# A change to a kernel

A Trainium2 kernel in raw Bass. Each change is traced through the code before it is run; then its result is given, and at the end why.

## The inputs

From the reference program:

~~~python
kernel_name = 'mk_sandwich_d1_jaxref_r4_f5bb2b'
~~~

The reference program's inputs, by name, type and shape:

~~~text
L0_attn_x: float32 [8, 512, 256]
L0_attn_Wqk_t: float32 [256, 256]
L0_attn_Wv_t: float32 [256, 256]
L0_attn_Wo_t: float32 [256, 256]
L0_attn_tau_t: float32 [16, 1, 1]
L0_attn_Wqk_c: float32 [256, 256]
L0_attn_Wv_c: float32 [256, 256]
L0_attn_Wo_c: float32 [256, 256]
L0_attn_tau_c: float32 [8, 1, 1]
L0_attn_ln1_w: float32 [256]
L0_attn_ln1_b: float32 [256]
L0_attn_ln2_w: float32 [256]
L0_attn_ln2_b: float32 [256]
L0_attn_gamma1: float32 [256]
L0_attn_gamma2: float32 [256]
L0_ffn_w_router: float32 [256, 8]
L0_ffn_w1: float32 [8, 256, 1024]
L0_ffn_b1: float32 [8, 1024]
L0_ffn_w2: float32 [8, 1024, 256]
L0_ffn_b2: float32 [8, 256]
~~~

## The kernel

This version passes the check below. Parts that the changes do not touch are left out, as marked.

~~~python
# ... lines 1 to 4 stand in the diff
from concourse import mybir
B, N, D = 8, 512, 256
H, DH = 16, 16
CH, CDH = 8, 32
NE, HID = 8, 1024
EPS = 1e-5
P = 128
C = N // P
KC = D // P
TOK = B * N
SUB = 256
HALVES = SUB // P
SUBTILES = (2 * TOK + NE * (SUB - 1)) // SUB
PAIRS = 2 * TOK // (2 * SUB)
SINGLES = SUBTILES - 2 * PAIRS
NUNITS = PAIRS + SINGLES
BLOCKS = HALVES * SUBTILES
STEPS_E = TOK // SUB
VE = 2 * NE
ROW = D + 4
W1ROW = (D + 1) * HID // P
W2ROW = HID * D // P + D
GROUPS = H // 4
SETS = 2 * GROUPS
UNITS = 4 * SETS
KA = 102
# ... lines 31 to 36 stand in the diff
                      ("iota8", 4 * NE), ("region", 4 * NE), ("token", B * C), ("steps", NE * STEPS_E),
                      ("before", VE * VE), ("regions", VE), ("expert_steps", VE), ("unit", SUBTILES),
# ... lines 39 to 45 left out
for _name, _width in [("gamma1", D), ("gamma2", D), ("tau_t", H), ("tau_c", 2), ("ln1_w", KC), ("ln1_b", KC),
# ... lines 47 to 55 left out
def schedule(eng, own):
    do = dict.fromkeys(STEPS + ["att", "att_end", "drain"], lambda *_: None)
    do.update(own)
    def body(b, par, att=True, early=False, pre=False, post=False, late=False, first=False):
# ... lines 60 to 71 left out
    body(0, 0, early=True, pre=True, first=True)
    body(1, 1, early=True, pre=True, post=True)
    with eng.Fori(0, B // 2 - 2) as lap:
        b = 2 * lap + 2
        body(b, 0, early=True, pre=True, post=True, late=True)
# ... lines 77 to 82 left out
def at_least(eng, sem, value):
    if not isinstance(value, int) or value > 0:
        eng.wait_ge(sem, value)
def wait_alone(eng, sem, value, spare):
    eng.wait_ge(sem, value)
    eng.sem_inc(spare, 1)
class Chain:
    def __init__(self, eng, sem, per):
        self.eng, self.sem, self.per, self.n, self.b = eng, sem, per, 0, 0
    def did(self, ins):
        ins.then_inc(self.sem, 1)
        self.n += 1
    def at(self, b):
        assert self.n in (0, self.per), (self.n, self.per)
        self.b, self.n = b, 0
    def wait(self, spare=None):
        self.eng.wait_ge(self.sem, self.b * self.per + self.n)
        if spare is not None:
            self.eng.sem_inc(spare, 1)
def program(nc, x, weights, vecs, consts, experts1, experts2, out):
    f32, bf16, i32, u32 = mybir.dt.float32, mybir.dt.bfloat16, mybir.dt.int32, mybir.dt.uint32
# ... lines 104 to 111 stand in the diff
    with outer:
        def make(ctx):
            return (lambda n, s, d: ctx.enter_context(nc.sbuf_tensor(n, s, d)),
                    lambda n, s, d: ctx.enter_context(nc.psum_tensor(n, s, d)),
                    lambda n: ctx.enter_context(nc.semaphore(n)))
        sb, _, sem = make(outer)
        alone = sem("alone")
        X = sb("X", [P, B * C, D], f32)
        KT = sb("KT", [P, NCONST], f32)
        COUNT = sb("COUNT", [P, C + 1, NE], f32)
        RI = sb("RI", [P, SUBTILES, HALVES], i32)
        WI = sb("WI", [P, NUNITS], i32)
        OK = sb("OK", [P, SUBTILES, HALVES], f32)
        DUMP = sb("DUMP", [P, SUBTILES, HALVES], f32)
        FE = sb("FE", [P, SUBTILES], f32)
# ... lines 127 to 129 left out
        def rsqrt(v, chain, out_ap, var, y, t):
            chain.did(v.tensor_scalar(y.bitcast(i32), var.bitcast(i32), -0.5, 1597463007.0, ALU.mult, ALU.add))
            chain.wait()
            for n in range(3):
                chain.did(v.tensor_tensor(t, y, y, ALU.mult))
                chain.wait()
                chain.did(v.scalar_tensor_tensor(t, t, -0.5, var, ALU.mult, ALU.mult))
# ... lines 137 to 143 stand in the diff
            chain.wait(alone)
# ... lines 145 to 154 stand in the diff
            W = sb("W", [P, 6, KC, D], f32)
            wqk, wv, wo, wqkc, wvt, woc = range(6)
# ... lines 157 to 160 left out
            MV = sb("MV", [P, C, 2], f32)
            SM = sb("SM", [P, 4, 2, C], f32)
            Z1 = sb("Z1", [P, C, D], f32)
            XT = sb("XT", [P, KC, N], f32)
            QF = sb("QF", [P, KC, N], f32)
            QR = sb("QR", [P, KC, N], f32)
            QP = sb("QP", [P, KC, 3, N], bf16)
            SQ = sb("SQ", [P, KC, N], f32)
            NF = sb("NF", [H, 2, N], f32)
            NP = sb("NP", [H, 3, N], bf16)
            OPA = sb("OPA", [KA, 2, 8 * N], bf16)
            OPB = sb("OPB", [KA, 2, 8 * N], bf16)
            VA = sb("VA", [P, 2, C, H, 32], f32)
# ... lines 174 to 178 left out
            ST2 = sb("ST2", [P, C, 6], f32)
            MV2 = sb("MV2", [P, C, 2], f32)
            SM2 = sb("SM2", [P, 6, C], f32)
            X1 = sb("X1", [P, C, D], f32)
# ... lines 183 to 188 left out
            AT = sb("AT", [P, 2, P], f32)
# ... lines 190 to 192 left out
            ZERO = sb("ZERO", [P, C * ROW], f32)
# ... lines 194 to 211 left out
            x_loaded, v_loaded, w_loaded, x_rest = sem("x_loaded"), sem("v_loaded"), sem("w_loaded"), sem("x_rest")
            setup_done, setup_pool, early_links = sem("setup_done"), sem("setup_pool"), sem("early_links")
            pre_links, post_links = sem("pre_links"), sem("post_links")
            z1_ready, rs_ready = sem("z1_ready"), sem("rs_ready")
# ... lines 216 to 219 left out
            q_written = sem("q_written")
# ... lines 221 to 224 left out
                                                              sem("lx_ready"), sem("at_ready"))
            mb_ready, we_ready, z3_ready, z3t_ready = sem("mb_ready"), sem("we_ready"), sem("z3_ready"), sem("z3t_ready")
# ... lines 227 to 233 stand in the diff
            @block.sync
            def _(sp):
                xv = x.rearrange("(b p c) e -> b p c e", p=P, c=C)
                sp.dma_start(X[:, 0:C, :], xv[0]).then_inc(x_loaded, 16)
                sp.dma_start(VV[:, :], vecs).then_inc(v_loaded, 16)
                sp.dma_start(KT[:, :], consts).then_inc(v_loaded, 16)
# ... lines 240 to 265 stand in the diff
                    if pos == 0:
                        load(b, 1)
                do = {"att": att}
                def clear(b, par):
                    at_least(sp, rows_free, b + 1)
                    sp.dma_start(rows.rearrange("(e b p r) f -> b p e (r f)", e=NE, b=B, p=P)[ds(b, 1)]
                                 .rearrange("a p e f -> (a p) e f"),
                                 ZERO[:, :].unsqueeze(1).to_broadcast([P, NE, C * ROW])).then_inc(rows_clear, 16)
# ... lines 274 to 280 left out
                schedule(sp, do)
            @block.gpsimd
# ... lines 283 to 296 stand in the diff
                        pool.wait_ge(qf_ready, KC * b + m + 1)
                        g.tensor_tensor(SQ[:, m, :], QF[:, m, :], QF[:, m, :], ALU.mult).then_inc(sq_ready, 1)
                    return step
                do["qk0"], do["qk1"] = qk(0), qk(1)
                def residual(b, par):
                    at_least(pool, z3_ready, b)
                    mus, rss = SM2[:, 4, :], SM2[:, 5, :]
                    pool.wait_ge(rs_ready, b + 1)
                    g.tensor_copy(mus, MU[:, ds(C * b, C)]).then_inc(x1_links, 1)
                    g.tensor_copy(rss, RS[:, ds(C * b, C)]).then_inc(x1_links, 1)
# ... lines 307 to 310 left out
                    g.tensor_tensor(X1[:, :, :], X1[:, :, :], rss.unsqueeze(2).to_broadcast([P, C, D]), ALU.mult
                                    ).then_inc(x1_ready, 1)
                do["residual"] = residual
                def prefix(b, par):
                    pool.wait_ge(rows_clear, 16 * (b + 1))
                    wait_alone(pool, slot_ready, b + 1, alone)
                    for c in range(C):
                        for k in range(2):
                            g.indirect_dma_start(out=rows, out_offset=IND(ap=SLOT[:, k, c:c + 1], axis=0),
                                                 in_=PAY[:, c, :], in_offset=None).then_inc(sent, 16)
# ... lines 321 to 332 stand in the diff
                def takep(b, j):
                    act.wait_ge(post_full, POST_USES * b + j + 1)
                    return PB[:, j % 2, :]
                def affine(dst, src, w, bias):
                    return a.activation(dst, src, ACT.Identity, scale=w, bias=bias)
# ... lines 338 to 343 left out
                def qk(m):
                    def step(b, par):
# ... lines 346 to 352 stand in the diff
                do["qk0"], do["qk1"] = qk(0), qk(1)
                def vv(i):
# ... lines 355 to 360 stand in the diff
                do["v0"], do["v1"] = vv(0), vv(1)
                def ontok(b, par):
                    for m in range(KC):
                        a.copy(OTN[:, m, :], takep(b, 4 + m)).then_inc(post_free[m], 1)
# ... lines 365 to 375 left out
                def mixc(b, par):
                    a.copy(MB[:, :, :], takep(b, 14).rearrange("p (k e) -> p k e", k=2)).then_inc(post_free[0], 1)
                do["mix"] = mixc
                def weff(b, par):
                    a.copy(WE[:, :, :], takep(b, 15).rearrange("p (k e) -> p k e", k=2)).then_inc(post_free[1], 1)
                do["weff"] = weff
                def z3t(b, par):
                    for k in range(KC):
                        a.copy(Z3T[:, k, :], takep(b, 18 + k)).then_inc(post_free[k], 1)
# ... lines 385 to 398 left out
                def evacuate(b, g):
# ... lines 400 to 402 left out
                    a.copy(OT[:, g, :], PO[:, :]).then_inc(po_read, 1)
# ... lines 404 to 423 left out
            def _(dve):
# ... lines 425 to 427 left out
                def scales():
                    dve.wait_ge(v_loaded, 32)
                    dve.wait_ge(w_loaded, 16)
                    v.tensor_scalar_mul(vec("tau_t"), vec("tau_t"), 2.0 / math.sqrt(DH))
                    v.tensor_scalar_mul(vec("tau_c"), vec("tau_c"), 2.0 / math.sqrt(N))
                    for k in range(KC):
                        v.tensor_tensor(W[:, wo, k, :], W[:, wo, k, :], vec("gamma1"), ALU.mult)
# ... lines 435 to 442 stand in the diff
                    dve.wait_ge(pre_full, PRE_USES * b + j + 1)
                def takep(b, j):
                    dve.wait_ge(post_full, POST_USES * b + j + 1)
                    return PB[:, j % 2, :]
                def xs(b, c, n=1):
                    return X[:, ds(C * b + c, n), :]
                do = {}
                def norm1(b, par):
                    early.at(b)
                    if isinstance(b, int) and b == 0:
# ... lines 453 to 459 stand in the diff
                    early.wait(alone)
                    for c in range(C):
# ... lines 462 to 471 stand in the diff
                                            ALU.subtract, ALU.mult)
                    i.then_inc(z1_ready, 1)
                    v.tensor_copy(RS[:, ds(C * b, C)], r[:, 0, :]).then_inc(rs_ready, 1)
                    if isinstance(b, int) and b == 0:
                        scales()
                do["norm1"] = norm1
                def qk(m):
                    def step(b, par):
# ... lines 480 to 486 left out
                        v.tensor_tensor(QP[:, m, 2, :], QR[:, m, :], QP[:, m, 1, :], ALU.subtract).then_inc(qp_ready, 1)
                    return step
                do["qk0"], do["qk1"] = qk(0), qk(1)
                def sq(b, par):
                    take(b, 4)
                    v.tensor_copy(NF[:, 0, :], PA[0:H, :]).then_inc(pre_free, 1)
# ... lines 493 to 499 left out
                    v.tensor_tensor(NP[:, 2, :], NF[:, 1, :], NP[:, 1, :], ALU.subtract).then_inc(np_ready, 1)
                do["sq"] = sq
                def untok(half):
                    def step(b, par):
                        if half == 0:
                            post.at(b)
                        for c in (2 * half, 2 * half + 1):
                            ps = takep(b, c).rearrange("p (h e) -> p h e", e=32)
                            post.did(v.reciprocal(REC[:, c, :], ps[:, :, DH]))
                            post.wait()
                            v.tensor_tensor(ON[:, c, :].rearrange("p (h e) -> p h e", e=DH), ps[:, :, 0:DH],
# ... lines 511 to 519 stand in the diff
                    dve.sem_inc(alone, 1)
                    for i in range(2):
                        v.tensor_tensor(X1[:, 2 * i:2 * i + 2, :], takep(b, 6 + i).rearrange("p (c e) -> p c e", c=2),
# ... lines 523 to 529 stand in the diff
                do["proj"] = proj
                def gram(b, par):
                    v.tensor_copy(GS[:, :, :], takep(b, 12)[:, 0:2 * P].rearrange("p (k e) -> p k e", k=2)).then_inc(post_free[0], 1)
                    emptied(dve, b, 12)
                    v.tensor_tensor(DG[:, :, :], GS[:, :, :], const("ident").unsqueeze(1).to_broadcast([P, 2, P]),
                                    ALU.mult).then_inc(dg_ready, 1)
# ... lines 536 to 553 left out
                def mixc(b, par):
# ... lines 555 to 560 left out
                    for q in range(4):
                        r = slice(CDH * q, CDH * q + CDH)
                        i = v.tensor_copy(AT[r, :, r], LX[r, :, :])
                    i.then_inc(at_ready, 1)
                do["mix"] = mixc
                def chan(b, par):
                    for i in range(2):
                        v.tensor_tensor(X1[:, 2 * i:2 * i + 2, :], takep(b, 16 + i).rearrange("p (c e) -> p c e", c=2),
# ... lines 569 to 581 stand in the diff
                    i.then_inc(z3_ready, 1)
                do["chan"] = chan
                def bc(ap):
                    return ap.unsqueeze(2).to_broadcast([P, C, NE])
                def logits(b, par):
                    post.b = b
                    ps = takep(b, 20)[:, 0:C * NE].rearrange("p (c e) -> p c e", e=NE)
                    post.did(v.reduce_max(R4[:, 0, :], ps, AX.X))
                    post.wait()
                    v.tensor_tensor(LG[:, :, :], ps, bc(R4[:, 0, :]), ALU.subtract).then_inc(post_free[0], 1)
# ... lines 592 to 600 left out
                    post.wait(alone)
                    for c in range(C):
                        post.did(v.max(TOP[:, c, :], PR[:, c, :]))
                    post.wait(alone)
# ... lines 605 to 615 left out
                    v.tensor_tensor(OH[:, 2, :, :], OH[:, 0, :, :], OH[:, 1, :, :], ALU.add).then_inc(oh_ready, 1)
                do["logits"] = logits
                def prefix(b, par):
# ... lines 619 to 633 left out
                    post.did(v.reduce_sum(SF[:, :, :], RK[:, 1:3, :, :], AX.X))
# ... lines 635 to 639 left out
                fill_tables(nc, dve, table_links, COUNT, const, free, (RI, WI, OK, DUMP, FE))
            @block.tensor
            def _(pe):
# ... lines 643 to 649 stand in the diff
                def givep(b, j):
                    pe.wait_ge(post_free[j % 2], BANK * b + j // 2 + 1)
# ... lines 652 to 692 left out
                def xt(k):
                    def step(b, par):
                        pe.wait_ge(z1_ready, b + 1)
# ... lines 696 to 699 left out
                    return step
                do["xt0"], do["xt1"] = xt(0), xt(1)
# ... lines 702 to 707 stand in the diff
                    return step
                do["qk0"], do["qk1"] = qk(0), qk(1)
                def sq(b, par):
                    ps = give(b, 4)
                    for m in range(KC):
                        pe.wait_ge(sq_ready, KC * b + m + 1)
                        i = t.matmul(ps[0:H, :], const("indicator")[:, H * m:H * m + H], SQ[:, m, :], start=(m == 0), stop=(m == KC - 1))
# ... lines 715 to 755 left out
                def proj(b, par):
                    if isinstance(b, int) and b == 0:
                        pe.wait_ge(setup_done, 1)
                    emptied(pe, b, 4)
                    emptied(pe, b, 5)
                    rows_times(b, 6, OTN, lambda k: W[:, wo, k, :])
# ... lines 762 to 809 left out
                def chan(b, par):
                    emptied(pe, b, 15)
                    rows_times(b, 16, X2T, lambda k: WE[:, k, :])
# ... lines 813 to 831 left out
                def prefix(b, par):
# ... lines 833 to 836 left out
                    t.matmul(ps[:, C * NE:2 * C * NE], const("ones"), sel, start=True, stop=True).then_inc(post_full, 1)
# ... lines 838 to 851 left out
def fill_tables(nc, dve, table_links, COUNT, const, free, tables):
    v, ALU, AX = nc.vector, mybir.AluOpType, mybir.AxisListType
    RI, WI, OK, DUMP, FE = tables
# ... lines 855 to 911 left out
    first, limit, expert, row = chosen[:, 0, :], chosen[:, 1, :], chosen[:, 2, :], take(S, HALVES)
# ... lines 913 to 927 left out
def stage2(nc, make, tables, const, alone, rows, ys, experts1, experts2):
    f32, f32r, i32 = mybir.dt.float32, mybir.dt.float32r, mybir.dt.int32
    ACT, ALU = mybir.ActivationFunctionType, mybir.AluOpType
    IND = bass.IndirectOffsetOnAxis
    RI, WI, OK, DUMP, FE = tables
    HC = HID // P
    PIECES = 4
    PIECE = KC * HID // PIECES
# ... lines 936 to 939 left out
    assert KC * HID == HC * D
    ctx = ExitStack()
    with ctx:
        sb, pb, sem = make(ctx)
        XG = sb("XG", [P, 2, TB, ROW], f32)
        WG1 = sb("WG1", [P, W1ROW], f32)
        WG2 = sb("WG2", [P, W2ROW], f32)
        B1 = sb("B1", [P, HC], f32)
        BW = sb("BW", [P, TB, D], f32)
        W1P = sb("W1P", [P, 2, KC * HID], f32r)
        W2P = sb("W2P", [P, 2, HC * D], f32r)
        XP = sb("XP", [P, 2, KC, WIDE], f32r)
        HP = sb("HP", [P, 2, HC * WIDE], f32r)
# ... lines 953 to 956 left out
        PT = pb("PT", [P, KC, WIDE], f32)
        PH = pb("PH", [P, BANKS, WIDE], f32)
        PY = pb("PY", [P, TB, D], f32)
        x_gathered = [sem("x_gathered0"), sem("x_gathered1")]
        w1_gathered, w2_gathered = sem("w1_gathered"), sem("w2_gathered")
        y_sent = [sem("y_sent0"), sem("y_sent1")]
        w1_hi, w1_lo, w2_hi, w2_lo = sem("w1_hi"), sem("w1_lo"), sem("w2_hi"), sem("w2_lo")
        b1_ready, g_ready, b2_ready = sem("b1_ready"), sem("g_ready"), sem("b2_ready")
        xt_full, x_hi, x_lo, note_links = sem("xt_full"), sem("x_hi"), sem("x_lo"), sem("note_links")
# ... lines 966 to 968 left out
        block = ctx.enter_context(nc.Block())
        def turn_blocks(t):
            return sum(blocks_of(u) for u in range(t % 2, t + 1, 2))
        def piece(tile, q):
            return tile[:, q * PIECE:(q + 1) * PIECE]
        def region(part, j):
            return HP[:, part, j * WIDE:(j + 1) * WIDE]
        def chunks_per_group(t):
            return HC // groups_of(t)
        def width(t):
            return blocks_of(t) * P
        def chunk_free(t, c):
            return first_group(t) + c // chunks_per_group(t) + 1
        @block.gpsimd
        def _(pool):
            g = nc.gpsimd
            def gather_rows(t):
# ... lines 986 to 988 left out
                for i in range(blocks_of(t)):
                    b = first_block(t) + i
                    g.indirect_dma_start(out=XG[:, t % 2, i, :], out_offset=None, in_=rows,
                                         in_offset=IND(ap=RI[:, b // HALVES, b % HALVES:b % HALVES + 1], axis=0)
                                         ).then_inc(x_gathered[t % 2], 16)
            def gather_first(t):
                if t >= 1:
                    pool.wait_ge(b1_ready, t)
                    pool.wait_ge(w1_lo, PIECES * t)
                g.indirect_dma_start(out=WG1[:, :], out_offset=None, in_=experts1,
                                     in_offset=IND(ap=WI[:, t:t + 1], axis=0)).then_inc(w1_gathered, 16)
            def gather_second(t):
                if t >= 1:
                    pool.wait_ge(b2_ready, t)
                    pool.wait_ge(w2_lo, PIECES * t)
                g.indirect_dma_start(out=WG2[:, :], out_offset=None, in_=experts2,
                                     in_offset=IND(ap=WI[:, t:t + 1], axis=0)).then_inc(w2_gathered, 16)
            def send(t):
                pool.wait_ge(y_ready, first_block(t + 1))
                for i in range(blocks_of(t)):
                    g.indirect_dma_start(out=ys, out_offset=IND(ap=DI[:, t % 2, i:i + 1], axis=0),
                                         in_=Y[:, t % 2, i, :], in_offset=None).then_inc(y_sent[t % 2], 16)
            def weigh_bias(t):
                n = blocks_of(t)
                pool.wait_ge(g_ready, t + 1)
                pool.wait_ge(w2_gathered, 16 * (t + 1))
                g.tensor_tensor(BW[:, 0:n, :], WG2[:, HC * D:].unsqueeze(1).to_broadcast([P, n, D]),
                                G[:, t % 2, 0:n].unsqueeze(2).to_broadcast([P, n, D]), ALU.mult).then_inc(b2_ready, 1)
            gather_first(0)
            gather_rows(0)
            gather_second(0)
            gather_rows(1)
            for t in range(NUNITS):
                if t + 1 < NUNITS:
                    gather_first(t + 1)
                if t >= 1:
                    send(t - 1)
                weigh_bias(t)
                if t + 1 < NUNITS:
                    gather_second(t + 1)
                if t + 2 < NUNITS:
                    gather_rows(t + 2)
            send(NUNITS - 1)
            for r in range(2):
                pool.wait_ge(y_sent[r], 16 * turn_blocks(NUNITS - 1 - (NUNITS - 1 - r) % 2))
        @block.scalar
        def _(act):
            a = nc.scalar
            def prepare(t):
                act.wait_ge(xt_full, t + 1)
                if t >= 1:
                    act.wait_ge(h_full, first_group(t))
                a.copy(XP[:, 0, :, 0:width(t)], PT[:, :, 0:width(t)]).then_inc(x_hi, 1)
                act.wait_ge(w1_gathered, 16 * (t + 1))
                a.copy(B1[:, :], WG1[:, KC * HID:]).then_inc(b1_ready, 1)
                for q in PIECE_ORDER:
                    a.copy(piece(W1P[:, 0, :], q), piece(WG1, q)).then_inc(w1_hi, 1)
                act.wait_ge(w2_gathered, 16 * (t + 1))
                for q in range(PIECES):
                    if t >= 1:
                        act.wait_ge(y_region, chunk_free(t - 1, 2 * q + 1))
                    a.copy(piece(W2P[:, 0, :], q), piece(WG2, q)).then_inc(w2_hi, 1)
            def hidden(t):
                n = chunks_per_group(t)
                act.wait_ge(b1_ready, t + 1)
                for j in range(groups_of(t)):
                    u = first_group(t) + j
                    act.wait_ge(h_full, u + 1)
                    for k in range(n):
                        r = PH[:, u % BANKS, k * width(t):(k + 1) * width(t)]
                        last = a.activation(r, r, ACT.Gelu_apprx_tanh, bias=B1[:, n * j + k:n * j + k + 1])
                    last.then_inc(h_raw, 1)
                    act.wait_ge(h_raw, u + 1)
                    if t >= 1:
                        act.wait_ge(y_region, first_group(t - 1) + j + 1)
                    a.copy(region(0, j), PH[:, u % BANKS, :]).then_inc(h_hi, 1)
            prepare(0)
            for t in range(NUNITS):
                hidden(t)
                if t + 1 < NUNITS:
                    prepare(t + 1)
        @block.vector
        def _(dve):
            v = nc.vector
            notes = Chain(dve, note_links, NOTES)
            def result(t, i):
                if i == 0:
                    dve.wait_ge(y_region, first_group(t + 1))
                    dve.wait_ge(b2_ready, t + 1)
# ... lines 1078 to 1081 left out
            def note(t):
# ... lines 1083 to 1094 left out
                notes.did(v.tensor_tensor(place, other, token, ALU.add))
                notes.wait()
                notes.did(v.tensor_tensor(G[:, r, 0:n], share, w1, ALU.add))
                notes.did(v.tensor_tensor(place, place, valid, ALU.mult))
                notes.wait()
                v.tensor_tensor(DI[:, r, 0:n], place, dump, ALU.add).then_inc(g_ready, 1)
            def prepare(t):
                dve.wait_ge(x_hi, t + 1)
                v.tensor_tensor(XP[:, 1, :, 0:width(t)], PT[:, :, 0:width(t)], XP[:, 0, :, 0:width(t)].bitcast(f32), ALU.subtract
                                ).then_inc(x_lo, 1)
                for n, q in enumerate(PIECE_ORDER):
                    dve.wait_ge(w1_hi, PIECES * t + n + 1)
                    v.tensor_tensor(piece(W1P[:, 1, :], q), piece(WG1, q), piece(W1P[:, 0, :], q).bitcast(f32), ALU.subtract
                                    ).then_inc(w1_lo, 1)
                note(t)
                for q in range(PIECES):
                    dve.wait_ge(w2_hi, PIECES * t + q + 1)
                    v.tensor_tensor(piece(W2P[:, 1, :], q), piece(WG2, q), piece(W2P[:, 0, :], q).bitcast(f32), ALU.subtract
                                    ).then_inc(w2_lo, 1)
            def hidden(t):
                for j in range(groups_of(t)):
                    u = first_group(t) + j
                    dve.wait_ge(h_hi, u + 1)
                    v.tensor_tensor(region(1, j), PH[:, u % BANKS, :], region(0, j).bitcast(f32), ALU.subtract
# ... lines 1119 to 1122 left out
            for t in range(NUNITS):
# ... lines 1124 to 1129 left out
        def _(pe):
            m = nc.tensor
            terms = ((0, 0), (0, 1), (1, 0))
            def first(t):
                n, w = chunks_per_group(t), width(t)
                pe.wait_ge(x_lo, t + 1)
                for j in range(groups_of(t)):
                    u = first_group(t) + j
                    if j == 0:
                        pe.wait_ge(w1_lo, PIECES * t + 2)
                    if n * j == HC // 2:
                        pe.wait_ge(w1_lo, PIECES * t + 4)
# ... lines 1142 to 1159 left out
            def second(t):
# ... lines 1161 to 1163 left out
                for c in range(HC):
# ... lines 1165 to 1167 left out
                    if c % 2 == 0:
                        pe.wait_ge(w2_lo, PIECES * t + c // 2 + 1)
# ... lines 1170 to 1183 left out
def stage3(nc, make, X, rsqrt, ys, out):
# ... lines 1185 to 1187 left out
    CC = 2 * C
    ctx = ExitStack()
    with ctx:
        sb, pb, sem = make(ctx)
        YC = sb("YC", [P, 2, 2, 2, C * D], f32)
        S = sb("S", [P, 2, CC, D], f32)
# ... lines 1194 to 1196 left out
        MV = sb("MVF", [P, CC, 2], f32)
        SM = sb("SMF", [P, 3, CC], f32)
        R = sb("RF3", [P, 2, 2, CC], f32)
        loaded = [[sem(f"y_loaded{slot}_{half}") for half in range(2)] for slot in range(2)]
# ... lines 1201 to 1203 left out
        block = ctx.enter_context(nc.Block())
# ... lines 1205 to 1207 left out
        def _(sp):
            for i in range(STEPS3):
                at_least(sp, summed, 2 * (i - 1))
                for h in range(2):
                    sp.dma_start(YC[:, i % 2, h, :, :], yv[2 * i + h]).then_inc(loaded[i % 2][h], 16)
        @block.gpsimd
        def _(pool):
            for i in range(STEPS3):
                at_least(pool, normed, CC * (i - 1))
                for h in range(2):
                    pool.wait_ge(loaded[i % 2][h], 16 * (i // 2 + 1))
                    y = YC[:, i % 2, h, :, :].rearrange("p k (c e) -> p k c e", c=C)
                    nc.gpsimd.tensor_tensor(S[:, i % 2, C * h:C * h + C, :], y[:, 0], y[:, 1], ALU.add).then_inc(summed, 1)
        @block.vector
        def _(dve):
            v = nc.vector
            chain = Chain(dve, links, 2 * CC + 11)
            var, y, t = (SM[:, n, :] for n in range(3))
            def add(i):
                at_least(dve, stored[i % 2], 32 * (i // 2))
                for h in range(2):
                    dve.wait_ge(normed, CC * i + C * h + C)
                    b = 2 * i + h
                    v.tensor_tensor(O[:, i % 2, C * h:C * h + C, :], T[:, i % 2, C * h:C * h + C, :],
                                    X[:, C * b:C * b + C, :], ALU.add).then_inc(added, 1)
            for i in range(STEPS3):
                chain.at(i)
                for c in range(CC):
                    if c % C == 0:
                        dve.wait_ge(summed, 2 * i + c // C + 1)
                    chain.did(v.bn_stats(ST[:, c, :], S[:, i % 2, c, :]))
                chain.wait()
                for c in range(CC):
                    chain.did(v.bn_aggr(MV[:, c, :], ST[:, c, :]))
                chain.wait()
                chain.did(v.tensor_scalar_add(var, MV[:, :, 1], EPS))
                chain.wait()
                at_least(dve, normed, CC * (i - 1))
                rsqrt(v, chain, R[:, i % 2, 0, :], var, y, t)
                v.scalar_tensor_tensor(R[:, i % 2, 1, :], MV[:, :, 0], -1.0, R[:, i % 2, 0, :], ALU.mult, ALU.mult
                                       ).then_inc(scaled, 1)
                dve.wait_ge(scaled, i + 1)
                if i > 0:
                    add(i - 1)
            add(STEPS3 - 1)
        @block.scalar
        def _(act):
            def store(i):
                for h in range(2):
                    act.wait_ge(added, 2 * i + h + 1)
                    act.dma_start(ov[2 * i + h], O[:, i % 2, C * h:C * h + C, :].rearrange("p c e -> p (c e)")
                                  ).then_inc(stored[i % 2], 16)
            for i in range(STEPS3):
                act.wait_ge(scaled, i + 1)
                at_least(act, added, 2 * (i - 1))
                for c in range(CC):
                    nc.scalar.activation(T[:, i % 2, c, :], S[:, i % 2, c, :], ACT.Identity, scale=R[:, i % 2, 0, c:c + 1],
                                         bias=R[:, i % 2, 1, c:c + 1]).then_inc(normed, 1)
                if i > 0:
                    store(i - 1)
            store(STEPS3 - 1)
            for slot in range(2):
                act.wait_ge(stored[slot], 16 * STEPS3)
# ... lines 1271 to 1330 left out
~~~

## The check

Each version is built for the chip and then run in the instruction-level simulator with its race detector on. The run must end, and the outputs must be finite and agree with the reference within bounds. A version can fail by a data race, a semaphore race, a deadlock, NaN or inf, wrong values, a read of memory that it has not written, or a refusal by the build. The simulator fills memory that was never written with NaN and refuses most reads of bytes that still belong to an earlier tile.

## Change 1, to the kernel above

~~~diff
--- before.py
+++ after.py
@@ -1,4 +1,5 @@
 import math
+import struct
 from contextlib import ExitStack
 import numpy as np
 import concourse.bass as bass
@@ -31,6 +32,7 @@
 PRE_USES, POST_USES = 7, 22
 BANK = POST_USES // 2
 LOADS = 16 * 14
+STORES = 16 * (H + 1)
 CONST = {}
 _at = 0
 for _name, _width in [("ident", P), ("lower", P), ("ones", P), ("neg_half", P), ("indicator", 2 * H),
@@ -104,8 +106,8 @@
     ACT, ALU, AX = mybir.ActivationFunctionType, mybir.AluOpType, mybir.AxisListType
     ds = bass.ds
     IND = bass.IndirectOffsetOnAxis
-    qs = nc.dram_tensor("q_parts", (KC, 3, P, N), bf16, kind="Internal").ap()
-    ns = nc.dram_tensor("norm_parts", (H, 3, N), bf16, kind="Internal").ap()
+    qs = nc.dram_tensor("q_parts", (KC, 3, DH, H // KC, N), bf16, kind="Internal").ap()
+    ns = nc.dram_tensor("norm_parts", (3, H, N), bf16, kind="Internal").ap()
     rows = nc.dram_tensor("expert_rows", (NE * TOK, ROW), f32, kind="Internal").ap()
     ys = nc.dram_tensor("choice_rows", (2 * TOK + SUBTILES * SUB, D), f32, kind="Internal").ap()
     outer = ExitStack()
@@ -137,7 +139,7 @@
                 chain.wait()
                 chain.did(v.scalar_tensor_tensor(out_ap if n == 2 else y, t, 1.5, y, ALU.add, ALU.mult))
                 chain.wait()
-        def stats(v, chain, src, st, mv, var, y, t, r):
+        def stats(v, chain, src, st, mv, var, signal):
             v.sem_inc(alone, 1)
             for c in range(C):
                 chain.did(v.bn_stats(st[:, c, :], src(c)))
@@ -145,10 +147,8 @@
             for c in range(C):
                 chain.did(v.bn_aggr(mv[:, c, :], st[:, c, :]))
             chain.wait()
-            chain.did(v.tensor_scalar_add(var, mv[:, :, 1], EPS))
-            chain.wait()
-            rsqrt(v, chain, r, var, y, t)
-        STATS = 19
+            v.tensor_scalar_add(var, mv[:, :, 1], EPS).then_inc(signal, 1)
+        STATS = 2 * C
         mix = ExitStack()
         with mix:
             sb, pb, sem = make(mix)
@@ -227,7 +227,11 @@
             lg_ready, pr_ready, oh_ready, slot_ready = sem("lg_ready"), sem("pr_ready"), sem("oh_ready"), sem("slot_ready")
             table_links = sem("table_links")
             rows_clear, x1_ready, x1_links = sem("rows_clear"), sem("x1_ready"), sem("x1_links")
+            half_ready = sem("half_ready")
             sent, rows_free = sem("sent"), sem("rows_free")
+            HALF = sb("HALF", [P, 2, C], f32)
+            var1_ready, root1_ready = sem("var1_ready"), sem("root1_ready")
+            var2_ready, root2_ready = sem("var2_ready"), sem("root2_ready")
             def emptied(eng, b, j):
                 eng.wait_ge(post_free[j % 2], BANK * b + j // 2 + 2)
             block = mix.enter_context(nc.Block())
@@ -240,26 +244,27 @@
                 sp.dma_start(W[:, :, :, :], weights.rearrange("p (w k n) -> p w k n", w=6, k=KC)).then_inc(w_loaded, 16)
                 for b in range(1, B):
                     sp.dma_start(X[:, C * b:C * b + C, :], xv[b]).then_inc(x_rest, 16)
-                sp.wait_ge(setup_pool, 4)
                 sp.wait_ge(setup_pool, 6)
                 def store(b, m):
                     wait_alone(sp, qp_ready, KC * b + m + 1, alone)
                     at_least(sp, op_loaded[m], LOADS * b)
-                    sp.dma_start(qs[m].rearrange("x p n -> p x n"), QP[:, m, :, :]).then_inc(q_written, 16)
+                    for h in range(H // KC):
+                        sp.dma_start(qs[m][:, :, h, :].rearrange("x d n -> d x n"), QP[DH * h:DH * h + DH, m, :, :]
+                                     ).then_inc(q_written, 16)
                 def store_norms(b):
                     at_least(sp, np_ready, b + 1)
-                    sp.dma_start(ns, NP[:, :, :]).then_inc(q_written, 16)
+                    sp.dma_start(ns.rearrange("x h n -> h x n"), NP[:, :, :]).then_inc(q_written, 16)
                 def load(b, m):
-                    wait_alone(sp, q_written, 48 * (b + 1), alone)
+                    wait_alone(sp, q_written, STORES * (b + 1), alone)
                     at_least(sp, s_full, UNITS * b - UNITS // 2 * (1 - m))
                     v = qs[m]
-                    src = [v[k].rearrange("(h d) n -> d h n", d=DH) for k in range(3)]
+                    src = [v[k] for k in range(3)]
                     a, o = OPA[:, m, :].rearrange("p (h n) -> p h n", h=8), OPB[:, m, :].rearrange("p (h n) -> p h n", h=8)
                     order_a, order_b = (0, 1, 2, 0, 1, 0), (0, 0, 0, 1, 1, 2)
                     for k in range(6):
                         sp.dma_start(a[DH * k:DH * k + DH], src[order_a[k]]).then_inc(op_loaded[m], 16)
                         sp.dma_start(o[DH * k:DH * k + DH], src[order_b[k]]).then_inc(op_loaded[m], 16)
-                    nv = ns[8 * m:8 * m + 8].rearrange("h x n -> x h n")
+                    nv = ns[:, 8 * m:8 * m + 8, :]
                     sp.dma_start(a[6 * DH:6 * DH + 3], nv).then_inc(op_loaded[m], 16)
                     sp.dma_start(o[6 * DH + 3:6 * DH + 6], nv).then_inc(op_loaded[m], 16)
                 def att(b, par, pos, first):
@@ -283,14 +288,18 @@
             def _(pool):
                 g = nc.gpsimd
                 pool.sem_inc(rows_free, 1)
+                two_ones = struct.unpack("<f", struct.pack("<I", 0x3F803F80))[0]
+                g.memset(OPA[6 * DH:KA, :, :].bitcast(f32), two_ones).then_inc(setup_pool, 1)
+                pool.wait_ge(z1_ready, 1)
+                pool.wait_ge(setup_pool, 1)
+                g.memset(OPB[6 * DH:KA, :, :].bitcast(f32), two_ones).then_inc(setup_pool, 1)
+                pool.wait_ge(setup_pool, 2)
                 g.memset(VA[:, :, :, :, :], 1.0).then_inc(setup_pool, 1)
                 g.memset(AT[:, :, :], 0.0).then_inc(setup_pool, 1)
                 g.memset(ZERO[:, :], 0.0).then_inc(setup_pool, 1)
                 g.memset(COUNT[:, :, :], 0.0).then_inc(setup_pool, 1)
-                pool.wait_ge(setup_pool, 4)
-                g.memset(OPA[6 * DH:KA, :, :], 1.0).then_inc(setup_pool, 1)
-                pool.wait_ge(setup_pool, 5)
-                g.memset(OPB[6 * DH:KA, :, :], 1.0).then_inc(setup_pool, 1)
+                g.memset(HALF[:, :, :], -0.5).then_inc(half_ready, 1)
+                pool.wait_ge(half_ready, 1)
                 do = {}
                 def qk(m):
                     def step(b, par):
@@ -321,12 +330,27 @@
                     pool.wait_ge(sent, 16 * 2 * C * (b + 1))
                     pool.sem_inc(rows_free, 1)
                 do["prefix"] = prefix
+                def norm1(b, par):
+                    if isinstance(b, int) and b == 0:
+                        pool.wait_ge(setup_pool, 6)
+                    pool.wait_ge(var1_ready, b + 1)
+                    g.tensor_tensor(SM[:, 3, :, :], SM[:, 0, :, :], HALF[:, 0:2, :], ALU.pow).then_inc(root1_ready, 1)
+                do["norm1"] = norm1
+                def root(b, n):
+                    pool.wait_ge(var2_ready, 3 * b + n + 1)
+                    g.tensor_tensor(SM2[:, 3, :], SM2[:, 0, :], HALF[:, 0, :], ALU.pow).then_inc(root2_ready, 1)
+                def proj(b, par):
+                    root(b, 0)
+                do["proj"] = proj
+                def chan(b, par):
+                    root(b, 1)
+                    root(b, 2)
+                do["chan"] = chan
                 schedule(pool, do)
             @block.scalar
             def _(act):
                 a = nc.scalar
                 act.wait_ge(v_loaded, 32)
-                act.wait_ge(setup_pool, 6)
                 do = {}
                 def take(b, j):
                     act.wait_ge(pre_full, PRE_USES * b + j + 1)
@@ -346,7 +370,7 @@
                         take(b, 2 + m)
                         at_least(act, sq_ready, KC * b)
                         at_least(act, qp_ready, KC * b)
-                        at_least(act, q_written, 48 * b)
+                        at_least(act, q_written, STORES * b)
                         a.copy(QF[:, m, :], PA[:, :]).then_inc(qf_ready, 1)
                         a.copy(QP[:, m, 0, :], PA[:, :]).then_inc(pre_free, 1)
                     return step
@@ -355,6 +379,8 @@
                     def step(b, par):
                         take(b, 5 + i)
                         at_least(act, pv_done, SETS * (b - 1))
+                        if isinstance(b, int) and b == 0:
+                            act.wait_ge(setup_pool, 6)
                         a.copy(VA[:, par, 2 * i:2 * i + 2, :, 0:DH],
                                PA[:, :].rearrange("p (c h d) -> p c h d", c=2, h=H)).then_inc(pre_free, 1)
                     return step
@@ -435,8 +461,8 @@
                         last = v.tensor_tensor(W[:, woc, k, :], W[:, woc, k, :], vec("gamma2"), ALU.mult)
                     last.then_inc(setup_done, 1)
                     dve.wait_ge(setup_done, 1)
-                    dve.wait_ge(setup_pool, 4)
-                early = Chain(dve, early_links, 2 * C + 3 + 10)
+                    dve.wait_ge(setup_pool, 6)
+                early = Chain(dve, early_links, 2 * C + 2)
                 pre = Chain(dve, pre_links, 2 * KC + 3)
                 post = Chain(dve, post_links, 3 * STATS + 5 * C + 25)
                 def take(b, j):
@@ -453,7 +479,7 @@
                         dve.wait_ge(x_loaded, 16)
                     if isinstance(b, int) and b == 1:
                         dve.wait_ge(x_rest, 16 * (B - 1))
-                    var, y, t, r = (SM[:, i, :, :] for i in range(4))
+                    var, r = SM[:, 0, :, :], SM[:, 3, :, :]
                     dve.sem_inc(alone, 1)
                     for c in range(C):
                         early.did(v.bn_stats(ST[:, c, :], X[:, ds(C * b + c, 1), :].rearrange("p a e -> p (a e)")))
@@ -462,10 +488,10 @@
                         early.did(v.bn_aggr(MV[:, c, :], ST[:, c, :]))
                     early.wait()
                     early.did(v.tensor_scalar_add(var[:, 0, :], MV[:, :, 1], EPS))
-                    early.did(v.tensor_scalar(var[:, 1, :], MV[:, :, 1], 1.0 + EPS, EPS * EPS, ALU.mult, ALU.add))
+                    v.tensor_scalar(var[:, 1, :], MV[:, :, 1], 1.0 + EPS, EPS * EPS, ALU.mult, ALU.add).then_inc(var1_ready, 1)
                     early.did(v.tensor_copy(MU[:, ds(C * b, C)], MV[:, :, 0]))
                     early.wait()
-                    rsqrt(v, early, r, var, y, t)
+                    dve.wait_ge(root1_ready, b + 1)
                     at_least(dve, pre_full, PRE_USES * (b - 1) + 2)
                     for c in range(C):
                         i = v.tensor_scalar(Z1[:, c:c + 1, :], xs(b, c), MV[:, c, 0:1], r[:, 1, c:c + 1],
@@ -511,9 +537,10 @@
                                             REC[:, c, :].unsqueeze(2).to_broadcast([P, H, DH]), ALU.mult).then_inc(post_free[c % 2], 1)
                     return step
                 do["untok0"], do["untok1"] = untok(0), untok(1)
-                def stats2(b, src):
-                    var, y, t, r = (SM2[:, i, :] for i in range(4))
-                    stats(v, post, src, ST2, MV2, var, y, t, r)
+                def stats2(b, n, src):
+                    var, r = SM2[:, 0, :], SM2[:, 3, :]
+                    stats(v, post, src, ST2, MV2, var, var2_ready)
+                    dve.wait_ge(root2_ready, 3 * b + n + 1)
                     return MV2, r
                 def proj(b, par):
                     dve.wait_ge(x1_ready, 2 * (b + 1))
@@ -523,7 +550,7 @@
                                         X1[:, 2 * i:2 * i + 2, :], ALU.add).then_inc(post_free[i], 1)
                     emptied(dve, b, 6)
                     emptied(dve, b, 7)
-                    mv, r = stats2(b, lambda c: X1[:, c, :])
+                    mv, r = stats2(b, 0, lambda c: X1[:, c, :])
                     for c in range(C):
                         i = v.tensor_scalar(Z2[:, c, :], X1[:, c, :], mv[:, c, 0:1], r[:, c:c + 1], ALU.subtract, ALU.mult)
                     i.then_inc(z2_ready, 1)
@@ -569,13 +596,13 @@
                                         X1[:, 2 * i:2 * i + 2, :], ALU.add).then_inc(post_free[i], 1)
                     emptied(dve, b, 16)
                     emptied(dve, b, 17)
-                    mv, r = stats2(b, lambda c: X1[:, c, :])
+                    mv, r = stats2(b, 1, lambda c: X1[:, c, :])
                     for c in range(C):
                         post.did(v.tensor_scalar(X1[:, c, :], X1[:, c, :], mv[:, c, 0:1], r[:, c:c + 1], ALU.subtract, ALU.mult))
                     post.wait()
                     post.did(v.tensor_tensor(xs(b, 0, C), xs(b, 0, C), X1[:, :, :], ALU.add))
                     post.wait()
-                    mv, r = stats2(b, lambda c: X[:, ds(C * b + c, 1), :].rearrange("p a e -> p (a e)"))
+                    mv, r = stats2(b, 2, lambda c: X[:, ds(C * b + c, 1), :].rearrange("p a e -> p (a e)"))
                     dve.wait_ge(rows_free, b + 1)
                     for c in range(C):
                         i = v.tensor_scalar(PAY[:, c:c + 1, 0:D], xs(b, c), mv[:, c, 0:1], r[:, c:c + 1], ALU.subtract, ALU.mult)
@@ -643,7 +670,6 @@
                 t = nc.tensor
                 ident = const("ident")
                 pe.wait_ge(v_loaded, 32)
-                pe.wait_ge(w_loaded, 16)
                 def give(b, j):
                     at_least(pe, pre_free, PRE_USES * b + j)
                     return PA
@@ -702,6 +728,8 @@
                 def qk(m):
                     def step(b, par):
                         ps = give(b, 2 + m)
+                        if isinstance(b, int) and b == 0:
+                            pe.wait_ge(w_loaded, 16)
                         for k in range(KC):
                             i = t.matmul(ps[:, :], W[:, wqk, k, m * P:m * P + P], XT[:, k, :], start=(k == 0), stop=(k == KC - 1))
                         i.then_inc(pre_full, 1)
~~~

### Trace

1. The diff, in order.
- Imports `struct`; adds `STORES = 16 * (H + 1)` = 272.
- DRAM `qs` becomes (2, 3, 16, 8, 512) and `ns` becomes (3, 16, 512).
- `stats` loses its Vector rsqrt and signals a semaphore; `STATS` goes from 19 to 2*C = 8.
- New semaphores `half_ready`, `var1_ready`, `root1_ready`, `var2_ready`, `root2_ready`; new SBUF tensor `HALF` [128, 2, 4] f32.
- SP: the wait on `setup_pool` 4 goes; `store` issues eight DMAs per m; `load` waits `STORES * (b + 1)`; source views change.
- Pool: memsets reordered, the ones written as f32 words, a new wait on `z1_ready`, a `HALF` memset, and new steps `norm1`, `proj`, `chan` that use `ALU.pow`.
- ACT: the `setup_pool` wait moves into `vv` for b = 0; `q_written` threshold `STORES * b`.
- DVE: `scales` waits 6; the `early` chain is 2*C+2; `norm1` and `stats2` wait for Pool's roots.
- PE: the `w_loaded` wait moves into `qk` for b = 0.

2. `qs` store. QP partition p = 16h + d. For h = 0, `QP[0:16, m, :, :]` is [16, 3, 512] and `qs[m][:, :, 0, :]` is [3, 16, 512], rearranged to [16, 3, 512]. For h = 7 the partitions are 112..127. The shapes agree. The load takes `v[k]` = [16, 8, 512] as (d, h, n), which is what the old rearrange `"(h d) n -> d h n"` gave. The contents match.

3. `ns`. The store maps [3, 16, 512] to (h, x, n), matching NP [16, 3, 512]. `nv` = `ns[:, 8m:8m+8, :]` is [3, 8, 512], matching `a[96:99]`. Agrees.

4. `q_written` count. Per batch, 2 m × 8 DMAs + 1 norm DMA = 17, times 16 = 272 = `STORES`. `load` for b = 0 waits 272, for b = 7 waits 2176; both are the full totals. ACT's wait before rewriting QP for batch b is 272*b. The DVE writes of QP and NP sit in partly omitted lines, so any threshold there is not visible.

5. `op_loaded[m]`: 12 operand DMAs + 2 norm DMAs = 14, so `LOADS` = 224 still holds.

6. The ones. bf16 1.0 is 0x3F80, so word 0x3F803F80 holds two of them, and the Python float made from it is an exact fp32. `OPA[96:102, :, :]` is [6, 2, 4096] bf16, or [6, 2, 2048] as f32. Each word writes two ones. The values are right.

7. Chain counts. The old `early` was 8 + 3 + 10 = 21 with the rsqrt. Now: four `bn_stats`, four `bn_aggr`, one `tensor_scalar_add`, one `tensor_copy` = 10 = 2*4 + 2. The old `STATS` 19 was 8 + 1 + 10; now only the 8 chained instructions remain. Both asserts in `Chain.at` hold on these lines.

8. Pool operands. `SM[:, 3, :, :]`, `SM[:, 0, :, :]` and `HALF[:, 0:2, :]` are all [128, 2, 4]; `SM2[:, 3, :]`, `SM2[:, 0, :]` and `HALF[:, 0, :]` are [128, 4]. All lie in SBUF, which suits Pool; the Trainium skill's GPSIMD page bars only PSUM. Whether Pool accepts `pow` in `tensor_tensor`, the Trainium skill does not say. `HALF` is written by a memset and `pool.wait_ge(half_ready, 1)` stands before any use. The growth is 32 bytes per partition.

9. `setup_pool` total: OPA 1, OPB 2, then VA, AT, ZERO, COUNT to 6. The waits at 6 by SP, ACT, DVE and Pool all ask for the full total, which is reachable if Pool gets through its setup. Does it? Pool's order is now:
- `pool.sem_inc(rows_free, 1)`,
- memset OPA, `setup_pool` = 1,
- `pool.wait_ge(z1_ready, 1)`,
- `pool.wait_ge(setup_pool, 1)`, memset OPB, and the rest,
- memset `HALF`, then `schedule(pool, do)`.

10. Who raises `z1_ready` to 1? The printed increment is DVE's `i.then_inc(z1_ready, 1)` on the last `Z1` instruction of `norm1`. PE's `xt` waits `z1_ready, b + 1`, which fits one increment per batch from that line.

11. DVE `norm1` at b = 0: wait `x_loaded` 16 (and any omitted wait), four `bn_stats`, four `bn_aggr`, then `var[:, 0, :]` and `var[:, 1, :]`, with `var1_ready` = 1. MU is copied, `early.wait()` is met. Next comes `dve.wait_ge(root1_ready, b + 1)`, that is `root1_ready` >= 1. The loop with `Z1[:, c:c + 1, :]` and its `z1_ready` increment come after that wait.

12. Who raises `root1_ready`? Only Pool's new `norm1`: `g.tensor_tensor(SM[:, 3, :, :], SM[:, 0, :, :], HALF[:, 0:2, :], ALU.pow).then_inc(root1_ready, 1)`. It is emitted inside `schedule(pool, do)`, after the whole setup, hence after `pool.wait_ge(z1_ready, 1)` on the same stream. It also waits `setup_pool` 6, which needs memsets behind that same wait.

13. Could the wait be passed by another route? Each engine has its own instruction stream and program counter, as the Trainium skill's architecture overview states, so Pool cannot skip a wait to reach `norm1`. Under the old code DVE computed the roots by itself through `rsqrt(v, early, r, var, y, t)`, so `z1_ready` would not depend on Pool; that call is removed here. The cycle is closed: Pool holds at `z1_ready` >= 1, DVE holds at `root1_ready` >= 1, and each increment lies behind the other's wait. It does not depend on timing.

14. What the others do meanwhile. SP issues its input loads and stops at `setup_pool` 6, with the value stuck at 1. PE stops at `z1_ready` 1. ACT stops at its first `pre_full` wait, since PE produces nothing that needs Z1. No engine can break the cycle.

15. Remaining places, briefly. `var2_ready` and `root2_ready`: three per batch, thresholds 3b + 1, 3b + 2, 3b + 3, and Pool's `proj` and `chan` give one and two roots; the counts agree. `var1_ready` rides on the second of two DVE instructions; an earlier one writes `var[:, 0, :]`. The Trainium skill says a held successor waits for a pipeline flush but that this is not a visibility fence; still, the cycle stops DVE straight after, before any wrong value can reach an output. PE's moved `w_loaded` stands before the first visible W read in `qk`. ACT's moved wait stands before its copy into VA.

16. Weighing. The layout, counts and bit pattern agree. The one certain fault is the circular wait between Pool's setup and DVE's first `norm1`, met in batch 0 on every schedule, before any store of a result. Possible refusal of `pow` or of the size-changing bitcast rests on nothing printed, and the possible ordering concern at `var1_ready` is weaker than the cycle. The forecast is a deadlock.

Verdict before the run: it deadlocks (chance of passing: 3 in 100).

### Result

The version deadlocked.

~~~text
DeadlockException: Deadlock detected!
simulate(): machine quiescent with 24 timeline(s) still parked — deadlock:
  core 0 I-1940: parked on SemWait { wait: SyncWait { sync_type: semaphore, id: 153, ant_name: Some("root1_ready"), wait_mode: sem_ge_imm, wait_value: Some(1), wait_reg: None }, receive_overhead_ns: 7 }
  core 0 I-3770: parked on SemWait { wait: SyncWait { sync_type: semaphore, id: 110, ant_name: Some("z1_ready"), wait_mode: sem_ge_imm, wait_value: Some(1), wait_reg: None }, receive_overhead_ns: 29 }
  core 0 I-484: parked on SemWait { wait: SyncWait { sync_type: semaphore, id: 110, ant_name: Some("z1_ready"), wait_mode: sem_ge_imm, wait_value: Some(1), wait_reg: None }, receive_overhead_ns: 8 }
[cut]
~~~

## Trying a fix

Steps 9 to 13 found it. I-1940, parked on root1_ready at 1, is DVE's wait; of the two z1_ready waits at 1, one is Pool's, the other PE's. The message is cut. Only Pool's added z1_ready wait need go; setup reads nothing of Z1.

~~~diff
--- before.py
+++ after.py
@@ -291,5 +291,4 @@
                 two_ones = struct.unpack("<f", struct.pack("<I", 0x3F803F80))[0]
                 g.memset(OPA[6 * DH:KA, :, :].bitcast(f32), two_ones).then_inc(setup_pool, 1)
-                pool.wait_ge(z1_ready, 1)
                 pool.wait_ge(setup_pool, 1)
                 g.memset(OPB[6 * DH:KA, :, :].bitcast(f32), two_ones).then_inc(setup_pool, 1)
~~~

Pool's setup now waits only on its own memsets, so setup_pool reaches 6, Pool reaches norm1 and raises root1_ready, and DVE goes on to z1_ready. No count or space changes. The OPA and OPB operand loads still wait for 6. Risks are faults the deadlock hid: accuracy of the Pool power, the new DRAM layout, the split stores, and waits in left-out lines. The printed counts agree, so a pass is likely. Chance of passing: 86 in 100.

The patched version passed the check.

The run confirms that the patch cures the deadlock; the patched version was not run on a chip. It gives up the change's placement of the OPB and later memsets behind the first Z1. Instead, `pool.wait_ge(setup_pool, 6)` in Pool's `norm1` still puts all six ahead of the first root, and so ahead of Z1.

## Why change 1 failed

The rule is that each engine has its own instruction stream, as the Trainium skill's architecture overview states, so a wait holds everything behind it on that stream. Before the change DVE computed its own roots through `rsqrt`, and Pool's setup waited on nothing from DVE, so this circle could not close.

A chip would hang too: the crossed waits stand in the program itself (not run).

The trace in hindsight. The forecast was right, with the real cause. Steps 9 to 13 decided it. The counts recompute: 17 stores times 16 is 272, 14 loads times 16 is 224, the `early` chain 10, `STATS` 8, `setup_pool` 6.

Step 4 left the DVE thresholds on QP and NP to omitted lines; the patched version passed with those lines as they are. The doubts about `pow` in `tensor_tensor` and the size-changing bitcast are settled for build and simulator, since the patched version keeps both. It also keeps `var1_ready` on the second DVE instruction, as step 15 describes, and the race detector raised nothing there.

To carry over. When work moves from one engine to another and the first engine then waits for it, list every wait ahead of the moved instruction on its new stream, one-time setup included, and check that none needs, directly or through another engine, a signal that comes after the new wait.
